# A change to a kernel

A Trainium2 kernel in Tile for eight cores. Each change is traced through the code before it is run; then its result is given, and at the end why.

## The inputs

From the reference program:

~~~python
kernel_name = 'mk_macaron_d1_jaxref_r8_394cdf'
~~~

The reference program's inputs, by name, type and shape, before any split over the cores:

~~~text
L0_attn_x: bfloat16 [8, 512, 256]
L0_attn_Wq: bfloat16 [256, 2048]
L0_attn_bq: bfloat16 [2048]
L0_attn_Wk: bfloat16 [256, 512]
L0_attn_bk: bfloat16 [512]
L0_attn_Wv: bfloat16 [256, 512]
L0_attn_bv: bfloat16 [512]
L0_attn_Wo: bfloat16 [2048, 256]
L0_attn_bo: bfloat16 [256]
L0_ffn_weight: bfloat16 [256, 256]
L0_ffn_bias: bfloat16 [256]
L0_ffn_ln_gamma: bfloat16 [256]
L0_ffn_ln_beta: bfloat16 [256]
~~~

## The kernel

This version passes the check below.

~~~python
import numpy as np
import ml_dtypes
import concourse.bass as bass
from concourse import mybir
from concourse.bass_isa import ReduceOp
from concourse.libnrt import Fabric, PhysicalAddress
from concourse.replica_groups import logical_to_physical_core_id
F32 = mybir.dt.float32
BF16 = mybir.dt.bfloat16
ACT = mybir.ActivationFunctionType
ALU = mybir.AluOpType
AX = mybir.AxisListType
S, E, NQ, NKV, HD = 512, 256, 16, 4, 128
WIN = 64
EPS = 1e-5
ENG = {mybir.EngineType.PE, mybir.EngineType.Activation, mybir.EngineType.DVE}
FT = True
REDO = (mybir.EngineType.PE, mybir.EngineType.Activation, mybir.EngineType.DVE, mybir.EngineType.Pool)
LOW, HIGH = 2.0 ** -49, 2.0 ** 56
GROUPS = [list(range(8))]
def input_shard_spec():
    return {"L0_attn_x": (("core_a", "core_b", "hbm"), None, None)}
def _tables():
    half = HD // 2
    freqs = 1.0 / 10000.0 ** (2.0 * np.arange(half, dtype=np.float64) / HD)
    ang = freqs[:, None] * np.arange(S, dtype=np.float64)[None, :]
    cos, sin = np.cos(ang), np.sin(ang)
    c2 = np.repeat(cos, 2, 0)
    s2 = np.repeat(sin, 2, 0)
    s2[1::2] *= -1.0
    kk = np.arange(128)[:, None]
    r = np.arange(64)[None, :]
    band = ((kk >= r) & (kk <= r + WIN)).astype(np.float64)
    first = band * (kk >= 64)
    masks = np.concatenate([first, band, band, band, band], 1)
    ident = np.eye(128)
    swap = np.zeros((128, 128))
    for p in range(128):
        swap[p ^ 1, p] = 1.0
    addm = np.where(masks[:, :320] > 0, 0.0, -1e30)
    return np.concatenate([c2, s2, masks, ident, swap, addm], 1).astype(ml_dtypes.bfloat16)
T_COS, T_SIN, T_MASK, T_ID, T_SW, T_ADD, T_N = 0, 512, 1024, 1344, 1472, 1600, 1920
def kernel(tc, ins, outs):
    nc = tc.nc
    out = outs[0]
    x_in = ins["L0_attn_x"]
    tabs_d = nc.inline_tensor(_tables(), name="tabs")
    from contextlib import ExitStack
    with ExitStack() as es:
        wp = es.enter_context(tc.sbuf_pool(name="weights", bufs=1))
        ap_ = es.enter_context(tc.sbuf_pool(name="acts", bufs=1))
        rp = es.enter_context(tc.sbuf_pool(name="rot", bufs=3))
        ps = es.enter_context(tc.psum_pool(name="psum", bufs=2))
        x_sb = wp.tile([128, 4, 256], BF16, name="x_sb")
        xr = x_in[0].rearrange("(i p) e -> p i e", p=128)
        fw = wp.tile([128, 2, 256], BF16, name="fw")
        tabs = wp.tile([128, T_N], BF16, name="tabs_sb")
        rows = wp.tile([20, 128], BF16, name="rows")
        gb = wp.tile([4, 128], BF16, name="gb")
        brow = wp.tile([1, 256], BF16, name="brow")
        bo_bc = wp.tile([128, 256], BF16, name="bo_bc")
        bv_bc = wp.tile([128, 512], BF16, name="bv_bc")
        wq = wp.tile([128, 2, 2048], BF16, name="wq")
        wk = wp.tile([128, 2, 512], BF16, name="wk")
        wv = wp.tile([128, 2, 512], BF16, name="wv")
        wo = wp.tile([128, 16, 256], BF16, name="wo")
        nc.sync.dma_start(out=fw[:], in_=ins["L0_ffn_weight"].rearrange("(c p) i -> p c i", p=128))
        nc.scalar.dma_start(out=x_sb[:, 0:2, :], in_=xr[:, 0:2, :])
        nc.sync.dma_start(out=gb[0:2, :], in_=ins["L0_ffn_ln_gamma"].rearrange("(c p) -> c p", p=128))
        nc.sync.dma_start(out=gb[2:4, :], in_=ins["L0_ffn_ln_beta"].rearrange("(c p) -> c p", p=128))
        nc.scalar.preload_act_table_set("natural_log_exp_and_others")
        nc.sync.dma_start(out=brow[:], in_=ins["L0_ffn_bias"].rearrange("(c n) -> c n", c=1))
        nc.sync.dma_start(out=x_sb[:, 2:4, :], in_=xr[:, 2:4, :])
        nc.sync.dma_start(out=wk[:], in_=ins["L0_attn_Wk"].rearrange("(c p) n -> p c n", p=128))
        nc.sync.dma_start(out=rows[0:16, :], in_=ins["L0_attn_bq"].rearrange("(h d) -> h d", d=128))
        nc.sync.dma_start(out=rows[16:20, :], in_=ins["L0_attn_bk"].rearrange("(h d) -> h d", d=128))
        nc.sync.dma_start(out=tabs[:, 0:T_MASK], in_=tabs_d[:, 0:T_MASK])
        wq_r = ins["L0_attn_Wq"].rearrange("(c p) n -> p c n", p=128)
        nc.sync.dma_start(out=wq[:, :, 0:512], in_=wq_r[:, :, 0:512])
        nc.sync.dma_start(out=tabs[:, T_MASK:T_ADD], in_=tabs_d[:, T_MASK:T_ADD])
        nc.sync.dma_start(out=wv[:], in_=ins["L0_attn_Wv"].rearrange("(c p) n -> p c n", p=128))
        for g in range(1, 4):
            nc.sync.dma_start(out=wq[:, :, g * 512:(g + 1) * 512], in_=wq_r[:, :, g * 512:(g + 1) * 512])
        wo_r = ins["L0_attn_Wo"].rearrange("(h p) n -> p h n", p=128)
        for g in range(2):
            nc.sync.dma_start(out=wo[:, g * 8:(g + 1) * 8, :], in_=wo_r[:, g * 8:(g + 1) * 8, :])
        swap = tabs[:, T_SW:T_SW + 128]
        ones = wp.tile([128, 128], BF16, name="ones")
        nc.gpsimd.memset(ones[:], 1.0)
        idt = wp.tile([128, 128], BF16, name="idt")
        nc.gpsimd.affine_select(out=idt[:], in_=ones[:], pattern=[[-1, 128]], compare_op=ALU.is_equal, fill=0.0, base=0, channel_multiplier=1)
        ident = idt[:]
        onesf = wp.tile([128, 128], F32, name="onesf")
        nc.vector.memset(onesf[:], 1.0)
        e1 = wp.tile([128, 3], F32, name="e1")
        nc.vector.memset(e1[:, 2:3], 2.0 ** -63)
        nc.vector.memset(e1[:, 0:1], EPS * EPS)
        nc.vector.memset(e1[:, 1:2], EPS)
        ones32 = wp.tile([128, 32], BF16, name="ones32")
        nc.vector.memset(ones32[:], 1.0)
        half = wp.tile([1, 128], BF16, name="half")
        nc.vector.memset(half[:], 0.5)
        nc.gpsimd.dma_start(out=bv_bc[:], in_=ins["L0_attn_bv"][:].partition_broadcast(128))
        nc.gpsimd.dma_start(out=bo_bc[:], in_=ins["L0_attn_bo"][:].partition_broadcast(128))
        nc.gpsimd.dma_start(out=tabs[:, T_ADD:T_N], in_=tabs_d[:, T_ADD:T_N])
        x1 = ap_.tile([128, 4, 256], F32, name="x1")
        x1b = ap_.tile([128, 4, 256], F32, name="x1b")
        x2 = ap_.tile([128, 4, 256], F32, name="x2")
        x2b = ap_.tile([128, 4, 256], F32, name="x2b")
        x3 = ap_.tile([128, 4, 256], BF16, name="x3")
        recv = [ap_.tile([128, 7, 256], BF16, name=f"recv{t}") for t in range(4)]
        xnT = ap_.tile([128, 2, S], BF16, name="xnT")
        krot = ap_.tile([128, NKV, 64 + S], BF16, name="krot")
        ksw = ap_.tile([128, NKV, 64 + S], BF16, name="ksw")
        nc.gpsimd.memset(krot[:, :, 0:64], 0.0)
        nc.gpsimd.memset(ksw[:, :, 0:64], 0.0)
        v_al = ap_.tile([128, 4, 512], BF16, name="v_al")
        v_sh = ap_.tile([128, 4, 512], BF16, name="v_sh")
        nc.gpsimd.memset(v_sh[0:64, 0, :], 0.0)
        stats = ap_.tile([128, 12, 6], F32, name="stats")
        mv = ap_.tile([128, 12, 2], F32, name="mv")
        rstd = ap_.tile([128, 12, 2], F32, name="rstd")
        t1h = [ap_.tile([128, NKV, 4, 256], BF16, name=f"t1h{h}") for h in range(2)]
        t2h = [ap_.tile([128, NKV, 4, 256], BF16, name=f"t2h{h}") for h in range(2)]
        otf = ap_.tile([128, NQ, 256], BF16, name="otf")
        chk = ap_.tile([128, 24], F32, name="chk")
        good = ap_.tile([128, 24], F32, name="good")
        goodb = ap_.tile([128, 2], BF16, name="goodb")
        flag = ap_.tile([1, 2], mybir.dt.int32, name="flag")
        warm = wp.tile([128, 8], BF16, name="warm")
        nc.gpsimd.partition_broadcast(warm[:], ones32[0:1, 0:8])
        def stat(stage, src, t):
            k = stage * 4 + t
            nc.vector.bn_stats(stats[:, k, :], src[:, t, :])
            nc.vector.bn_aggr(mv[:, k, :], stats[:, k, :])
        def scale(stage, t, double):
            k = stage * 4 + t
            nc.scalar.activation(rstd[:, k, 0:1], mv[:, k, 1:2], ACT.Ln, bias=e1[:, 0:1] if double else e1[:, 1:2], scale=1.0 + EPS if double else 1.0)
            nc.scalar.activation(rstd[:, k, 1:2], rstd[:, k, 0:1], ACT.Exp, scale=-0.5)
        def xhat(stage, src, t):
            k = stage * 4 + t
            xh = rp.tile([128, 256], BF16, name="xh")
            nc.vector.tensor_scalar(out=xh[:], in0=src[:, t, :], scalar1=mv[:, k, 0:1], scalar2=rstd[:, k, 1:2], op0=ALU.subtract, op1=ALU.mult)
            return xh
        def tpose(xh, dst, ptag):
            tp = ps.tile([128, 2, 128], BF16, name="tp", tag=ptag)
            for c in range(2):
                nc.tensor.transpose(tp[:, c, :], xh[:, c * 128:(c + 1) * 128], ident)
            nc.scalar.copy(dst, tp[:])
        def ends(stage, tiles, double):
            k, n = stage * 4 + tiles[0], len(tiles)
            nc.scalar.activation(rstd[:, k:k + n, 0], mv[:, k:k + n, 1], ACT.Ln, bias=e1[:, 0:1] if double else e1[:, 1:2], scale=1.0 + EPS if double else 1.0)
            nc.scalar.activation(rstd[:, k:k + n, 1], rstd[:, k:k + n, 0], ACT.Exp, scale=-0.5)
        xT = ap_.tile([128, 2, S], BF16, name="xT")
        nrm = ap_.tile([128, 4], F32, name="nrm")
        asum = wp.tile([128, 2], F32, name="asum")
        junk = wp.tile([128, 256], BF16, name="junk")
        thr = wp.tile([128, 3], F32, name="thr")
        wraw = wp.tile([128, 2, 256], BF16, name="wraw")
        gbT = wp.tile([128, 4], F32, name="gbT")
        betaB = wp.tile([128, 2, 128], BF16, name="betaB")
        pos = wp.tile([128, 2, 256], BF16, name="pos")
        nwT = wp.tile([128, 2, 256], BF16, name="nwT")
        wT = wp.tile([128, 2, 256], BF16, name="wT")
        cs = wp.tile([128, 256], F32, name="cs")
        fb = wp.tile([128, 256], F32, name="fb")
        bT = wp.tile([128, 20], F32, name="bT")
        G, Bt = {}, {}
        def x_T(t):
            tpose(x_sb[:, t, :], xT[:, :, t * 128:(t + 1) * 128], "o")
        def shift(t):
            nc.vector.tensor_scalar(out=nrm[:, t:t + 1], in0=mv[:, t, 0:1], scalar1=rstd[:, t, 1:2], scalar2=-1.0, op0=ALU.mult, op1=ALU.mult)
        def fb_mm(dst, last=True):
            nc.tensor.matmul(dst, half[:], brow[:], start=last, stop=False)
            for c in range(2):
                nc.tensor.matmul(dst, betaB[:, c, :], nwT[:, c, :], start=False, stop=(c == 1))
        def rest(t):
            G[t] = ps.tile([128, 256], F32, name="g", tag="q")
            nc.tensor.matmul(G[t][:], ident, x_sb[:, t, :], start=True, stop=False)
            fb_mm(G[t][:], last=False)
        def base(t):
            Bt[t] = rp.tile([128, 256], F32, name="Bt")
            nc.vector.scalar_tensor_tensor(out=Bt[t][:], in0=cs[:], scalar=nrm[:, t:t + 1], in1=G[t][:], op0=ALU.mult, op1=ALU.add)
        def main(t):
            f = ps.tile([128, 256], F32, name="f", tag="s")
            for c in range(2):
                nc.tensor.matmul(f[:], xT[:, c, t * 128:(t + 1) * 128], wT[:, c, :], start=(c == 0), stop=(c == 1))
            return f
        def join(t, f):
            nc.vector.scalar_tensor_tensor(out=x1[:, t, :], in0=f[:], scalar=rstd[:, t, 1:2], in1=Bt[t][:], op0=ALU.mult, op1=ALU.add)
        with tc.manual_schedule(engines=ENG):
            nc.vector.tensor_reduce(out=asum[:, 0:1], in_=fw[:, 0, :], axis=AX.X, op=ALU.add, apply_absolute_value=True)
            nc.scalar.activation(junk[:], fw[:, 1, :], ACT.Abs, accum_out=asum[:, 1:2])
            wraw_ps = ps.tile([128, 2, 256], BF16, name="wraw_ps", tag="s")
            for ic in range(2):
                for oc in range(2):
                    nc.tensor.transpose(wraw_ps[:, ic, oc * 128:(oc + 1) * 128], fw[:, oc, ic * 128:(ic + 1) * 128], ident)
            nc.scalar.copy(wraw[:], wraw_ps[:])
            tot = ps.tile([128, 2], F32, name="tot", tag="m", bufs=1)
            nc.tensor.matmul(tot[:], onesf[:], asum[:], start=True, stop=True)
            stat(0, x_sb, 0)
            stat(0, x_sb, 1)
            nc.vector.tensor_reduce(out=thr[:, 2:3], in_=tot[:], axis=AX.X, op=ALU.add)
            nc.vector.tensor_scalar(out=thr[:, 0:1], in0=thr[:, 2:3], scalar1=0.5 / 65536.0, scalar2=0.5 * EPS, op0=ALU.mult, op1=ALU.add)
            nc.vector.tensor_scalar(out=thr[:, 1:2], in0=thr[:, 2:3], scalar1=-0.5 / 65536.0, scalar2=-0.5 * EPS, op0=ALU.mult, op1=ALU.add)
            x_T(0)
            x_T(1)
            ends(0, (0, 1), True)
            nc.vector.tensor_scalar(out=pos[:], in0=wraw[:], scalar1=thr[:, 0:1], scalar2=None, op0=ALU.is_gt)
            nc.vector.scalar_tensor_tensor(out=nwT[:], in0=wraw[:], scalar=thr[:, 1:2], in1=pos[:], op0=ALU.is_lt, op1=ALU.subtract)
            gb_ps = ps.tile([128, 4], BF16, name="gb_ps", tag="m", bufs=1)
            nc.tensor.transpose(gb_ps[:], gb[:], ident[0:4, 0:4])
            nc.scalar.mul(gbT[:], gb_ps[:], -0.5)
            for c in range(2):
                nc.scalar.mul(betaB[:, c, :], onesf[:], gbT[:, 2 + c:3 + c])
            for c in range(2):
                nc.vector.tensor_scalar_mul(wT[:, c, :], nwT[:, c, :], gbT[:, c:c + 1])
            rest(0)
            f0 = main(0)
            cs_ps = ps.tile([128, 256], F32, name="cs_ps", tag="w", bufs=1)
            for c in range(2):
                nc.tensor.matmul(cs_ps[:], ones[:], wT[:, c, :], start=(c == 0), stop=(c == 1))
            nc.scalar.copy(cs[:], cs_ps[:])
            rest(1)
            f1 = main(1)
            shift(0)
            shift(1)
            base(0)
            join(0, f0)
            stat(1, x1, 0)
            scale(1, 0, False)
            base(1)
            join(1, f1)
            xh0 = xhat(1, x1, 0)
            tpose(xh0, xnT[:, :, 0:128], "o")
            stat(1, x1, 1)
            scale(1, 1, False)
            x_T(2)
            x_T(3)
            bT_ps = ps.tile([128, 20], BF16, name="bT_ps", tag="m", bufs=1)
            nc.tensor.transpose(bT_ps[:], rows[:], ident[0:20, 0:20])
            nc.scalar.copy(bT[:], bT_ps[:])
            xh1 = xhat(1, x1, 1)
            tpose(xh1, xnT[:, :, 128:256], "o")
            stat(0, x_sb, 2)
            stat(0, x_sb, 3)
            ends(0, (2, 3), True)
        def fb_make():
            fb_ps = ps.tile([128, 256], F32, name="fb_ps", tag="w", bufs=1)
            fb_mm(fb_ps[:])
            nc.scalar.copy(fb[:], fb_ps[:])
        cos_t = tabs[:, T_COS:T_COS + S]
        sin_t = tabs[:, T_SIN:T_SIN + S]
        wq_v = wq[:].rearrange("p c (h d) -> p c h d", d=HD)
        wk_v = wk[:].rearrange("p c (h d) -> p c h d", d=HD)
        def proj(w, h0, bcol, dst, tsl):
            for hh in range(2):
                qp = ps.tile([128, 2, 256], F32, name="qp", tag="q")
                for j in range(2):
                    for c in range(2):
                        nc.tensor.matmul(qp[:, j, :], w[:, c, h0 + 2 * hh + j], xnT[:, c, tsl], start=(c == 0), stop=(c == 1))
                for j in range(2):
                    k = 2 * hh + j
                    nc.scalar.activation(dst[:, k, :], qp[:, j, :], ACT.Identity, bias=bT[:, bcol + k:bcol + k + 1])
        def k_proj(hf):
            tsl = slice(hf * 256, hf * 256 + 256)
            kr = rp.tile([128, NKV, 256], BF16, name="qa")
            proj(wk_v, 0, 16, kr, tsl)
            u1 = rp.tile([128, NKV, 256], BF16, name="t1")
            u2 = rp.tile([128, NKV, 256], BF16, name="t2")
            for kh in range(2):
                hs = slice(2 * kh, 2 * kh + 2)
                nc.vector.tensor_mul(u1[:, hs], kr[:, hs], cos_t[:, None, tsl].to_broadcast([128, 2, 256]))
                nc.vector.tensor_mul(u2[:, hs], kr[:, hs], sin_t[:, None, tsl].to_broadcast([128, 2, 256]))
            return u1, u2
        def k_rot(hf, u):
            u1, u2 = u
            t0 = hf * 256
            for kh in range(2):
                hs = slice(2 * kh, 2 * kh + 2)
                kp2 = ps.tile([128, 2, 256], F32, name="kp2", tag="q")
                nc.tensor.matmul(kp2[:], ident, u1[:, hs, :], start=True, stop=False)
                nc.tensor.matmul(kp2[:], swap, u2[:, hs, :], start=False, stop=True)
                nc.scalar.copy(krot[:, hs, 64 + t0:64 + t0 + 256], kp2[:])
                for a in range(2):
                    b = 1 - a
                    nc.sync.dma_start(out=ksw[a::2, hs, 64 + t0:64 + t0 + 256], in_=krot[b::2, hs, 64 + t0:64 + t0 + 256])
        def v_proj(t, ptag):
            vp = ps.tile([128, 512], F32, name="vp", tag=ptag)
            for c in range(2):
                nc.tensor.matmul(vp[:], xnT[:, c, t * 128:(t + 1) * 128], wv[:, c, :], start=(c == 0), stop=(c == 1))
            nc.vector.tensor_add(v_al[:, t, :], vp[:], bv_bc[:])
            nc.sync.dma_start(out=v_sh[64:128, t, :], in_=v_al[0:64, t, :])
            if t < 3:
                nc.sync.dma_start(out=v_sh[0:64, t + 1, :], in_=v_al[64:128, t, :])
        T, PP, R, O = {}, {}, {}, {}
        wacc = {}
        def q_proj(s):
            hf, kv = divmod(s, 4)
            tsl = slice(hf * 256, hf * 256 + 256)
            qa = rp.tile([128, 4, 256], BF16, name="qa")
            proj(wq_v, kv * 4, kv * 4, qa, tsl)
            T[s] = qa, t1h[hf][:, kv], t2h[hf][:, kv]
        def q_rot(s, which):
            tsl = slice(s // 4 * 256, s // 4 * 256 + 256)
            tab = sin_t if which else cos_t
            nc.vector.tensor_mul(T[s][1 + which], T[s][0][:], tab[:, None, tsl].to_broadcast([128, 4, 256]))
        def scores(s):
            hf, kv = divmod(s, 4)
            t0 = hf * 256
            _, t1, t2 = T.pop(s)
            P = PP[s] = rp.tile([128, 4, 4, 64], BF16, name="P")
            sps = []
            for bh in range(2):
                sp = ps.tile([128, 2, 256], F32, name="sp", tag="s")
                sps.append(sp)
                for j in range(2):
                    b = 2 * bh + j
                    kb = t0 + b * 64
                    nc.tensor.matmul(sp[:, j, :], krot[:, kv, kb:kb + 128], t1[:, :, b * 64:b * 64 + 64], start=True, stop=False)
                    nc.tensor.matmul(sp[:, j, :], ksw[:, kv, kb:kb + 128], t2[:, :, b * 64:b * 64 + 64], start=False, stop=True)
                nc.scalar.activation(P[:, 2 * bh:2 * bh + 2], sp[:].rearrange("p b (h q) -> p b h q", h=4), ACT.Exp, scale=HD ** -0.5,
                                     accum_out=chk[:, 2 * s + bh:2 * s + bh + 1])
        def mask(s, bh):
            hf, kv = divmod(s, 4)
            Pv = PP[s][:, 2 * bh:2 * bh + 2]
            m0 = T_MASK + 64 * (2 * bh + (1 if hf else 0))
            mk = tabs[:, m0:m0 + 128].rearrange("p (b q) -> p b q", b=2)[:, :, None, :].to_broadcast([128, 2, 4, 64])
            nc.vector.tensor_mul(Pv, Pv, mk)
        def sums(s):
            P = PP[s]
            sm = ps.tile([128, 256], F32, name="sm", tag="m", bufs=1)
            for b in range(4):
                nc.tensor.matmul(sm[32 * b:32 * b + 32, :], ones32[:], P[:, b], start=True, stop=True, tile_position=(0, 32 * b))
            R4 = rp.tile([128, 256], BF16, name="R4")
            lns = rp.tile([128, 256], F32, name="lns")
            nc.scalar.activation(lns[:], sm[:], ACT.Ln, bias=e1[:, 2:3])
            nc.scalar.activation(R4[:], lns[:], ACT.Exp, scale=-1.0, accum_out=chk[:, 16 + s:17 + s])
            Rb = R[s] = rp.tile([128, 4, 256], BF16, name="Rb")
            for b in range(4):
                nc.gpsimd.partition_broadcast(Rb[:, b, :], R4[32 * b:32 * b + 1, :])
        def av(s, bh):
            hf, kv = divmod(s, 4)
            P = PP[s]
            op = ps.tile([128, 2, 256], F32, name="op", tag="o")
            for j in range(2):
                b = 2 * bh + j
                gb_ = hf * 4 + b
                vt = v_al if gb_ % 2 else v_sh
                nc.tensor.matmul(op[:, j, :], vt[:, gb_ // 2, kv * 128:(kv + 1) * 128], P[:, b], start=True, stop=True)
            return op
        def normalize(s, bh, op):
            if bh == 0:
                O[s] = rp.tile([128, 4, 256], BF16, name="OT")
            ov = O[s][:, :, bh * 128:(bh + 1) * 128].rearrange("p h (b q) -> p b h q", b=2)
            nc.vector.tensor_mul(ov, op[:].rearrange("p b (h q) -> p b h q", h=4), R[s][:, 2 * bh:2 * bh + 2, :].rearrange("p b (h q) -> p b h q", h=4))
        def outp(s):
            hf, kv = divmod(s, 4)
            OT = O.pop(s)
            if kv == 0:
                wacc[hf] = ps.tile([128, 2, 256], F32, name="wacc", tag="w", bufs=1)
            w = wacc[hf]
            for j in range(2):
                for h in range(4):
                    nc.tensor.matmul(w[:, j, :], OT[:, h, j * 128:(j + 1) * 128], wo[:, kv * 4 + h, :],
                                     start=(kv == 0 and h == 0 and j == 0), stop=(kv == 3 and h == 3), skip_group_check=True)
        x2T = ap_.tile([128, 2, S], BF16, name="x2T")
        def end_a(hf, w=None):
            w = wacc[hf] if w is None else w
            for j in range(2):
                t = 2 * hf + j
                nc.vector.tensor_add(x2[:, t, :], w[:, j, :], x1b[:, t, :])
                stat(2, x2, t)
                scale(2, t, True)
        def end_b(hf):
            for j in range(2):
                t = 2 * hf + j
                tpose(xhat(2, x2, t), x2T[:, :, t * 128:(t + 1) * 128], "q")
                nc.vector.tensor_add(x2b[:, t, :], x2[:, t, :], fb[:])
        def end_c(hf):
            for j in range(2):
                t = 2 * hf + j
                f = ps.tile([128, 256], F32, name="f", tag="q")
                for c in range(2):
                    nc.tensor.matmul(f[:], x2T[:, c, t * 128:(t + 1) * 128], wT[:, c, :], start=(c == 0), stop=(c == 1))
                nc.vector.tensor_add(x3[:, t, :], f[:], x2b[:, t, :])
        def judge(hf):
            nc.vector.tensor_scalar(out=good[:, 12 * hf:12 * hf + 8], in0=chk[:, 8 * hf:8 * hf + 8], scalar1=HIGH, scalar2=None, op0=ALU.is_le)
            nc.vector.tensor_scalar(out=good[:, 12 * hf + 8:12 * hf + 12], in0=chk[:, 16 + 4 * hf:20 + 4 * hf], scalar1=1.0 / LOW, scalar2=None, op0=ALU.is_le)
            nc.vector.tensor_reduce(out=goodb[:, hf:hf + 1], in_=good[:, 12 * hf:12 * hf + 12], axis=AX.X, op=ALU.min)
        def verdict(hf):
            cnt = ps.tile([1, 1], F32, name="cnt", tag="m", bufs=1)
            nc.tensor.matmul(cnt[:], ones32[:, 0:1], goodb[:, hf:hf + 1], start=True, stop=True)
            nc.vector.tensor_copy(flag[0:1, hf:hf + 1], cnt[:])
        def repair(hf, ops=None):
            fl = nc.values_load(flag[0:1, hf:hf + 1], engines=REDO)
            with tc.If(fl < 128, preferred_fallthrough_block=FT):
                redo(hf, ops)
        def redo(hf, ops):
            t0 = hf * 256
            for kv in range(NKV):
                sf = rp.tile([128, 4, 4, 64], F32, name="sf", bufs=1)
                for bh in range(2):
                    sp = ps.tile([128, 2, 256], F32, name="spf", tag="s")
                    for j in range(2):
                        b = 2 * bh + j
                        kb = t0 + b * 64
                        nc.tensor.matmul(sp[:, j, :], krot[:, kv, kb:kb + 128], t1h[hf][:, kv, :, b * 64:b * 64 + 64], start=True, stop=False)
                        nc.tensor.matmul(sp[:, j, :], ksw[:, kv, kb:kb + 128], t2h[hf][:, kv, :, b * 64:b * 64 + 64], start=False, stop=True)
                    a0 = T_ADD + 64 * (2 * bh + (1 if hf else 0))
                    am = tabs[:, a0:a0 + 128].rearrange("p (b q) -> p b q", b=2)[:, :, None, :].to_broadcast([128, 2, 4, 64])
                    nc.vector.tensor_add(sf[:, 2 * bh:2 * bh + 2], sp[:].rearrange("p b (h q) -> p b h q", h=4), am)
                sf2 = sf[:].rearrange("p b h q -> p (b h q)")
                red = rp.tile([128, 1024], F32, name="red", bufs=1)
                nc.gpsimd.partition_all_reduce(red[:], sf2, 128, ReduceOp.max)
                nc.vector.tensor_tensor(out=sf2, in0=sf2, in1=red[:], op=ALU.subtract)
                nc.scalar.activation(sf2, sf2, ACT.Exp, scale=HD ** -0.5)
                nc.gpsimd.partition_all_reduce(red[:], sf2, 128, ReduceOp.add)
                nc.vector.reciprocal(red[:], red[:])
                pf = rp.tile([128, 4, 256], BF16, name="pf", bufs=1)
                nc.vector.tensor_mul(pf[:].rearrange("p b x -> p (b x)"), sf2, red[:])
                for bh in range(2):
                    last = hf == 1 and kv == 3
                    op = ops[bh] if last else ps.tile([128, 2, 256], F32, name="opf", tag="q")
                    for j in range(2):
                        b = 2 * bh + j
                        gb_ = hf * 4 + b
                        vt = v_al if gb_ % 2 else v_sh
                        nc.tensor.matmul(op[:, j, :], vt[:, gb_ // 2, kv * 128:(kv + 1) * 128], pf[:, b], start=True, stop=True)
                    if not last:
                        ov = otf[:, 4 * kv:4 * kv + 4, bh * 128:(bh + 1) * 128].rearrange("p h (b q) -> p b h q", b=2)
                        nc.scalar.copy(ov, op[:].rearrange("p b (h q) -> p b h q", h=4))
            if hf == 1:
                nc.vector.memset(R[7][:], 1.0)
            w = wacc[hf]
            nh = 12 if hf else 16
            for j in range(2):
                for h in range(nh):
                    nc.tensor.matmul(w[:, j, :], otf[:, h, j * 128:(j + 1) * 128], wo[:, h, :], start=(h == 0 and j == 0), stop=(hf == 0 and h == nh - 1), skip_group_check=True)
        def send(cc, t):
            for arm in tc.SwitchCoreId([mybir.EngineType.Pool], n=128):
                r = arm.logical % 8
                if r == 0:
                    if t == 0:
                        cc.wait_entry_barrier(synchronizes=[])
                    cc.wait_inc(cc.sems[t], 3 * 16 + 4 * 8, acquire=[recv[t][:]])
                    continue
                tgt = PhysicalAddress.from_phys(logical_to_physical_core_id(arm.logical - r))
                pa = arm.pa
                mask_ = Fabric.Trn2.get_dma_mask(pa.rid, int(pa.se_id), tgt.rid, int(tgt.se_id))
                cc.remote_dma(recv[t][:, r - 1, :], x3[:, t, :], remote_sem=cc.sems[t],
                              pid=tgt.pnc, routing_id=tgt.rid, dma_engine_mask=mask_)
        def store(pid, tiles):
            with tc.If(pid == 0):
                for t in tiles:
                    nc.sync.dma_start(out=out[0, t * 128:(t + 1) * 128, :], in_=x3[:, t, :])
                for t in tiles:
                    nc.sync.dma_start(out=out[1:8, t * 128:(t + 1) * 128, :].rearrange("r p e -> p r e"), in_=recv[t][:])
        u = k_proj(0)
        q_proj(0)
        k_rot(0, u)
        q_rot(0, 0)
        q_rot(0, 1)
        v_proj(0, "o")
        v_proj(1, "o")
        q_proj(1)
        for t in (0, 1):
            nc.vector.tensor_add(x1b[:, t, :], x1[:, t, :], bo_bc[:])
        q_rot(1, 0)
        q_rot(1, 1)
        fb_make()
        for t in (2, 3):
            rest(t)
            f = main(t)
            shift(t)
            base(t)
            join(t, f)
        for t in (2, 3):
            stat(1, x1, t)
            scale(1, t, False)
        hold, fl = {}, {}
        with tc.collective(replica_groups=GROUPS, shared_outs=[r[:] for r in recv], sems=4) as cc:
            for s in range(8):
                scores(s)
                if s >= 1:
                    ops = [av(s - 1, 0), av(s - 1, 1)]
                if s == 0:
                    for t in (2, 3):
                        tpose(xhat(1, x1, t), xnT[:, :, t * 128:(t + 1) * 128], "o")
                if s < 6:
                    q_proj(s + 2)
                for bh in range(2):
                    mask(s, bh)
                    if s >= 1:
                        normalize(s - 1, bh, ops[bh])
                if s == 0:
                    hold["u"] = k_proj(1)
                if s == 1:
                    k_rot(1, hold["u"])
                    for t in (2, 3):
                        v_proj(t, "o")
                if s == 5:
                    end_b(0)
                sums(s)
                if s < 6:
                    q_rot(s + 2, 0)
                    q_rot(s + 2, 1)
                if s == 2:
                    for t in (2, 3):
                        nc.vector.tensor_add(x1b[:, t, :], x1[:, t, :], bo_bc[:])
                if s == 5:
                    end_c(0)
                if s >= 1:
                    outp(s - 1)
                if s == 4:
                    judge(0)
                    verdict(0)
                    repair(0)
                    end_a(0)
            judge(1)
            ops = [av(7, 0), av(7, 1)]
            verdict(1)
            repair(1, ops)
            send(cc, 0)
            send(cc, 1)
            normalize(7, 0, ops[0])
            normalize(7, 1, ops[1])
            outp(7)
            end_a(1)
            end_b(1)
            end_c(1)
            send(cc, 2)
            send(cc, 3)
        pid = nc.sync.partition_id()
        store(pid, [0, 1])
        store(pid, [2, 3])
~~~

## The check

Each version is built for the chip and then run in the instruction-level simulator with its race detector on. The run must end, and the outputs must be finite and agree with the reference within bounds. A version can fail by a data race, a semaphore race, a deadlock, NaN or inf, wrong values, a read of memory that it has not written, or a refusal by the build. The simulator fills memory that was never written with NaN and refuses most reads of bytes that still belong to an earlier tile. Tile gives a tile its slot at its first write; tiles of one tag take their slots in the order in which the code first writes them, while other ready work may be reordered; a deadlock over slots is found when the kernel is built.

## Change 1, to the kernel above

~~~diff
--- before.py
+++ after.py
@@ -90,6 +90,8 @@
         idt = wp.tile([128, 128], BF16, name="idt")
         nc.gpsimd.affine_select(out=idt[:], in_=ones[:], pattern=[[-1, 128]], compare_op=ALU.is_equal, fill=0.0, base=0, channel_multiplier=1)
         ident = idt[:]
+        heat = wp.tile([128, 512], BF16, name="heat")
+        nc.vector.memset(heat[:], 0.0)
         onesf = wp.tile([128, 128], F32, name="onesf")
         nc.vector.memset(onesf[:], 1.0)
         e1 = wp.tile([128, 3], F32, name="e1")
@@ -188,67 +190,6 @@
             return f
         def join(t, f):
             nc.vector.scalar_tensor_tensor(out=x1[:, t, :], in0=f[:], scalar=rstd[:, t, 1:2], in1=Bt[t][:], op0=ALU.mult, op1=ALU.add)
-        with tc.manual_schedule(engines=ENG):
-            nc.vector.tensor_reduce(out=asum[:, 0:1], in_=fw[:, 0, :], axis=AX.X, op=ALU.add, apply_absolute_value=True)
-            nc.scalar.activation(junk[:], fw[:, 1, :], ACT.Abs, accum_out=asum[:, 1:2])
-            wraw_ps = ps.tile([128, 2, 256], BF16, name="wraw_ps", tag="s")
-            for ic in range(2):
-                for oc in range(2):
-                    nc.tensor.transpose(wraw_ps[:, ic, oc * 128:(oc + 1) * 128], fw[:, oc, ic * 128:(ic + 1) * 128], ident)
-            nc.scalar.copy(wraw[:], wraw_ps[:])
-            tot = ps.tile([128, 2], F32, name="tot", tag="m", bufs=1)
-            nc.tensor.matmul(tot[:], onesf[:], asum[:], start=True, stop=True)
-            stat(0, x_sb, 0)
-            stat(0, x_sb, 1)
-            nc.vector.tensor_reduce(out=thr[:, 2:3], in_=tot[:], axis=AX.X, op=ALU.add)
-            nc.vector.tensor_scalar(out=thr[:, 0:1], in0=thr[:, 2:3], scalar1=0.5 / 65536.0, scalar2=0.5 * EPS, op0=ALU.mult, op1=ALU.add)
-            nc.vector.tensor_scalar(out=thr[:, 1:2], in0=thr[:, 2:3], scalar1=-0.5 / 65536.0, scalar2=-0.5 * EPS, op0=ALU.mult, op1=ALU.add)
-            x_T(0)
-            x_T(1)
-            ends(0, (0, 1), True)
-            nc.vector.tensor_scalar(out=pos[:], in0=wraw[:], scalar1=thr[:, 0:1], scalar2=None, op0=ALU.is_gt)
-            nc.vector.scalar_tensor_tensor(out=nwT[:], in0=wraw[:], scalar=thr[:, 1:2], in1=pos[:], op0=ALU.is_lt, op1=ALU.subtract)
-            gb_ps = ps.tile([128, 4], BF16, name="gb_ps", tag="m", bufs=1)
-            nc.tensor.transpose(gb_ps[:], gb[:], ident[0:4, 0:4])
-            nc.scalar.mul(gbT[:], gb_ps[:], -0.5)
-            for c in range(2):
-                nc.scalar.mul(betaB[:, c, :], onesf[:], gbT[:, 2 + c:3 + c])
-            for c in range(2):
-                nc.vector.tensor_scalar_mul(wT[:, c, :], nwT[:, c, :], gbT[:, c:c + 1])
-            rest(0)
-            f0 = main(0)
-            cs_ps = ps.tile([128, 256], F32, name="cs_ps", tag="w", bufs=1)
-            for c in range(2):
-                nc.tensor.matmul(cs_ps[:], ones[:], wT[:, c, :], start=(c == 0), stop=(c == 1))
-            nc.scalar.copy(cs[:], cs_ps[:])
-            rest(1)
-            f1 = main(1)
-            shift(0)
-            shift(1)
-            base(0)
-            join(0, f0)
-            stat(1, x1, 0)
-            scale(1, 0, False)
-            base(1)
-            join(1, f1)
-            xh0 = xhat(1, x1, 0)
-            tpose(xh0, xnT[:, :, 0:128], "o")
-            stat(1, x1, 1)
-            scale(1, 1, False)
-            x_T(2)
-            x_T(3)
-            bT_ps = ps.tile([128, 20], BF16, name="bT_ps", tag="m", bufs=1)
-            nc.tensor.transpose(bT_ps[:], rows[:], ident[0:20, 0:20])
-            nc.scalar.copy(bT[:], bT_ps[:])
-            xh1 = xhat(1, x1, 1)
-            tpose(xh1, xnT[:, :, 128:256], "o")
-            stat(0, x_sb, 2)
-            stat(0, x_sb, 3)
-            ends(0, (2, 3), True)
-        def fb_make():
-            fb_ps = ps.tile([128, 256], F32, name="fb_ps", tag="w", bufs=1)
-            fb_mm(fb_ps[:])
-            nc.scalar.copy(fb[:], fb_ps[:])
         cos_t = tabs[:, T_COS:T_COS + S]
         sin_t = tabs[:, T_SIN:T_SIN + S]
         wq_v = wq[:].rearrange("p c (h d) -> p c h d", d=HD)
@@ -456,19 +397,91 @@
                     nc.sync.dma_start(out=out[0, t * 128:(t + 1) * 128, :], in_=x3[:, t, :])
                 for t in tiles:
                     nc.sync.dma_start(out=out[1:8, t * 128:(t + 1) * 128, :].rearrange("r p e -> p r e"), in_=recv[t][:])
-        u = k_proj(0)
-        q_proj(0)
-        k_rot(0, u)
-        q_rot(0, 0)
-        q_rot(0, 1)
-        v_proj(0, "o")
-        v_proj(1, "o")
+        def heat_pe(n, cols):
+            hp = ps.tile([128, 512], F32, name="hp", tag="w", bufs=1)
+            for _ in range(n):
+                nc.tensor.matmul(hp[:, 0:cols], heat[:, 0:128], heat[:, 0:cols], start=True, stop=True)
+        with tc.manual_schedule(engines=ENG):
+            heat_pe(5, 512)
+            nc.vector.tensor_reduce(out=asum[:, 0:1], in_=fw[:, 0, :], axis=AX.X, op=ALU.add, apply_absolute_value=True)
+            nc.scalar.activation(junk[:], fw[:, 1, :], ACT.Abs, accum_out=asum[:, 1:2])
+            wraw_ps = ps.tile([128, 2, 256], BF16, name="wraw_ps", tag="s")
+            for ic in range(2):
+                for oc in range(2):
+                    nc.tensor.transpose(wraw_ps[:, ic, oc * 128:(oc + 1) * 128], fw[:, oc, ic * 128:(ic + 1) * 128], ident)
+            nc.scalar.copy(wraw[:], wraw_ps[:])
+            tot = ps.tile([128, 2], F32, name="tot", tag="m", bufs=1)
+            nc.tensor.matmul(tot[:], onesf[:], asum[:], start=True, stop=True)
+            stat(0, x_sb, 0)
+            stat(0, x_sb, 1)
+            nc.vector.tensor_reduce(out=thr[:, 2:3], in_=tot[:], axis=AX.X, op=ALU.add)
+            nc.vector.tensor_scalar(out=thr[:, 0:1], in0=thr[:, 2:3], scalar1=0.5 / 65536.0, scalar2=0.5 * EPS, op0=ALU.mult, op1=ALU.add)
+            nc.vector.tensor_scalar(out=thr[:, 1:2], in0=thr[:, 2:3], scalar1=-0.5 / 65536.0, scalar2=-0.5 * EPS, op0=ALU.mult, op1=ALU.add)
+            x_T(0)
+            x_T(1)
+            ends(0, (0, 1), True)
+            nc.vector.tensor_scalar(out=pos[:], in0=wraw[:], scalar1=thr[:, 0:1], scalar2=None, op0=ALU.is_gt)
+            nc.vector.scalar_tensor_tensor(out=nwT[:], in0=wraw[:], scalar=thr[:, 1:2], in1=pos[:], op0=ALU.is_lt, op1=ALU.subtract)
+            gb_ps = ps.tile([128, 4], BF16, name="gb_ps", tag="m", bufs=1)
+            nc.tensor.transpose(gb_ps[:], gb[:], ident[0:4, 0:4])
+            nc.scalar.mul(gbT[:], gb_ps[:], -0.5)
+            for c in range(2):
+                nc.scalar.mul(betaB[:, c, :], onesf[:], gbT[:, 2 + c:3 + c])
+            for c in range(2):
+                nc.vector.tensor_scalar_mul(wT[:, c, :], nwT[:, c, :], gbT[:, c:c + 1])
+            shift(0)
+            shift(1)
+            for t in range(2):
+                G[t] = ps.tile([128, 256], F32, name="g", tag="q")
+                nc.tensor.matmul(G[t][:], ident, x_sb[:, t, :], start=True, stop=False)
+                nc.tensor.matmul(G[t][:], half[:], brow[:], start=False, stop=False)
+            heat_pe(4, 128)
+            for c in range(2):
+                nc.tensor.matmul(G[0][:], betaB[:, c, :], nwT[:, c, :], start=False, stop=(c == 1))
+            cs_ps = ps.tile([128, 256], F32, name="cs_ps", tag="w", bufs=1)
+            for c in range(2):
+                nc.tensor.matmul(cs_ps[:], ones[:], wT[:, c, :], start=(c == 0), stop=(c == 1))
+            nc.scalar.copy(cs[:], cs_ps[:])
+            f0 = main(0)
+            for c in range(2):
+                nc.tensor.matmul(G[1][:], betaB[:, c, :], nwT[:, c, :], start=False, stop=(c == 1))
+            f1 = main(1)
+            fb_ps = ps.tile([128, 256], F32, name="fb_ps", tag="w", bufs=1)
+            fb_mm(fb_ps[:])
+            base(0)
+            join(0, f0)
+            base(1)
+            stat(1, x1, 0)
+            scale(1, 0, False)
+            join(1, f1)
+            xh0 = xhat(1, x1, 0)
+            stat(1, x1, 1)
+            scale(1, 1, False)
+            heat_pe(4, 256)
+            tpose(xh0, xnT[:, :, 0:128], "o")
+            xh1 = xhat(1, x1, 1)
+            tpose(xh1, xnT[:, :, 128:256], "o")
+            bT_ps = ps.tile([128, 20], BF16, name="bT_ps", tag="m", bufs=1)
+            nc.tensor.transpose(bT_ps[:], rows[:], ident[0:20, 0:20])
+            nc.scalar.copy(bT[:], bT_ps[:])
+            nc.scalar.copy(fb[:], fb_ps[:])
+            stat(0, x_sb, 2)
+            stat(0, x_sb, 3)
+            u = k_proj(0)
+            x_T(2)
+            x_T(3)
+            q_proj(0)
+            k_rot(0, u)
+            ends(0, (2, 3), True)
+            q_rot(0, 0)
+            q_rot(0, 1)
+            v_proj(0, "o")
+            v_proj(1, "o")
         q_proj(1)
         for t in (0, 1):
             nc.vector.tensor_add(x1b[:, t, :], x1[:, t, :], bo_bc[:])
         q_rot(1, 0)
         q_rot(1, 1)
-        fb_make()
         for t in (2, 3):
             rest(t)
             f = main(t)
~~~

### Trace

1. The diff, hunk by hunk.
 - Hunk 1: new SBUF tile `heat` [128, 512] BF16 in `wp`, zeroed by VectorE.
 - Hunk 2: the `manual_schedule` block and `fb_make` are removed from their old place.
 - Hunk 3: `heat_pe(n, cols)` is added. It writes PSUM tile `hp` (tag "w", bufs=1).
 - Hunk 3: the block returns after `store` with three `heat_pe` calls. `G[0]` and `G[1]` are opened together (tag "q"), `shift` comes earlier, and `fb_ps` (tag "w") is filled inside the block with its copy to `fb` further down.
 - Hunk 3: `k_proj(0)`, `q_proj(0)`, `k_rot`, `q_rot`, `v_proj(0)` and `v_proj(1)` now lie inside the block.
 - Hunk 3: the later `fb_make()` call is gone.

2. `heat`. Is it written before it is read? `nc.vector.memset(heat[:], 0.0)` covers all 512 columns. `heat_pe` reads `heat[:, 0:128]` as stationary and `heat[:, 0:cols]` as moving, with cols 512, 128 and 256. Output [128, 512] F32 is 2048 bytes per partition, exactly one 2 KiB bank, and both operands are BF16 in SBUF. The tile adds 1 KiB per partition. Legal and written.

3. Names used in the moved block. `k_proj` needs `cos_t`, `sin_t` and `wk_v`, which are bound before the block's new place. `fb_mm`, `rest`, `main` and `join` are defined above. `bT` is read by `proj` as bias; `nc.scalar.copy(bT[:], bT_ps[:])` precedes `k_proj(0)`. `xnT[:, :, 0:256]` is filled by the `tpose` of xh0 and xh1, both before `k_proj(0)`. No unwritten read here.

4. `shift(0)` and `shift(1)` moved up. Each reads `mv[:, t, 0:1]` and `rstd[:, t, 1:2]`. `stat(0, x_sb, 0)`, `stat(0, x_sb, 1)` and `ends(0, (0, 1), True)` stand earlier. For tiles 2 and 3 the later loop calls `shift(t)` after `ends(0, (2, 3), True)`. `nrm` keeps its values.

5. Two open groups under tag "q". Could the start of `G[1]` clear the written-bits of `G[0]`? Each `g` tile is padded to its own bank, and tag "q" has two slots. The Trainium skill's PSUM page confines the clear of `first_mm` to the bank that holds the output. `G[0]` runs ident, half, betaB c=0, betaB c=1 with stop; `G[1]` does the same. Sums are intact.

6. Slots of tag "q" afterwards. `k_proj(0)` writes two `qp` tiles. The first needs `G[0]` released, by `base(0)`; the second needs `G[1]` released, by `base(1)`. Both reads stand before `k_proj(0)` on VectorE, and `G[1]` is complete well before. `q_proj(0)` and `k_rot` follow, each tile read by ScalarE shortly after its matmuls. No cycle.

7. Tag "s": `wraw_ps`, then f0, then f1. With two slots f1 waits for the copy of `wraw_ps`, which is far earlier. Tag "m": `tot` is read by `tensor_reduce` before `gb_ps`, which is read by `nc.scalar.mul(gbT...)` before `bT_ps`. Both close. Tag "o" holds `tp` tiles, each copied straight after its transposes, and then the `vp` tiles of `v_proj(0, "o")` and `v_proj(1, "o")`, each read by `nc.vector.tensor_add` straight after its matmuls.

8. Tag "w", bufs=1. First writes in the block, in code order, are:
 - hp#1 (`heat_pe(5, 512)`)
 - hp#2 (`heat_pe(4, 128)`)
 - `cs_ps`
 - `fb_ps`
 - hp#3 (`heat_pe(4, 256)`)

 hp#1 and hp#2 have no reader, so each slot frees after its last matmul. `cs_ps` frees at `nc.scalar.copy(cs[:], cs_ps[:])`, which stands before `fb_mm`, and that copy waits only for the two `cs_ps` matmuls. `fb_ps` can therefore be written.

9. hp#3: when does its slot free? The only reader of `fb_ps` is `nc.scalar.copy(fb[:], fb_ps[:])`. The order as written is:
 - PE: `fb_mm(fb_ps[:])`, `heat_pe(4, 256)`, xh0 transposes, xh1 transposes, `bT_ps` transpose.
 - ScalarE: Ln/Exp of `scale(1, 0, False)`, Ln/Exp of `scale(1, 1, False)`, copy of xh0's `tp` into `xnT[:, :, 0:128]`, copy of xh1's `tp`, copy of `bT`, copy of `fb`.

 The first matmul of hp#3 needs the one "w" slot, hence the `fb` copy. The `fb` copy stands on ScalarE behind xh0's `tp` copy. That copy needs `nc.tensor.transpose(tp[:, c, :], ...)`, which stands on PE behind hp#3. The chain closes on itself.

10. Can the engines reorder out of it? The block is under `tc.manual_schedule(engines=ENG)`, and ENG names PE, Activation and DVE, the engines in the cycle included, so the code's order is the issue order there. The Trainium skill's TensorE page gives PE's queue only the power to pull weight loads ahead of matmuls, with matmuls in program order; ScalarE is strict FIFO. Neither lets the transpose pass hp#3 or the `fb` copy pass xh0's copy. No second "w" slot exists: the `hp`, `cs_ps` and `fb_ps` allocations all say bufs=1. The dependency does not rest on timing.

11. Did the old code have this shape? There `fb_make` wrote `fb_ps` and copied it at once, with no other "w" tile between the write and the read. The fault comes from putting hp#3 between the two.

12. The rest. `k_rot(0, u)` still follows `k_proj(0)`; `v_proj` reads `wv` and `xnT`, written before; `end_b` reads `fb`, which would be written in the block. The collective, `send` and `store` lines are unchanged. No second fault appears.

13. Weighing. Steps 2 to 7 and 12 leave nothing open. Step 9 gives a certain cycle: hp#3 waits for the release of `fb_ps`, that release waits for the `fb` copy, which waits behind the xh0 copy, which waits behind hp#3. It involves slot allocation, so the build should find it before any value is computed. The one reservation is how strictly `manual_schedule` keeps the written order; a scheduler free to reorder could hoist the `fb` copy. The forecast is a deadlock.

Verdict before the run: it deadlocks (chance of passing: 5 in 100).

### Result

The version deadlocked.

~~~text
concourse.bass_interp.DeadlockException: Deadlock detected!
Tile hp_293 (needed by I-294, InstMatmult from kernel.py::403) is waiting for a slot of tag 'w' of pool 'psum' (bufs=1); all of that tag's slots are held by fb_ps_273.
If the tiles on a line above must be live at the same time, raise bufs= for their tag or give some of them another tag.
Core 0, ins I-295, InstMatmult from kernel.py::403 deadlocked waiting for instruction I-294, InstMatmult from kernel.py::403 to start in instruction I-295
Core 0, ins I-296, InstMatmult from kernel.py::403 deadlocked waiting for instruction I-295, InstMatmult from kernel.py::403 to start in instruction I-296
Core 0, ins I-299, InstMatmult from kernel.py::150 deadlocked waiting for instruction I-297, InstMatmult from kernel.py::403 to start in instruction I-299
Core 0, ins I-300, InstMatmult from kernel.py::150 deadlocked waiting for instruction I-299, InstMatmult from kernel.py::150 to start in instruction I-300
Core 0, ins I-301, InstTensorCopy from kernel.py::151 deadlocked waiting for instruction I-300, InstMatmult from kernel.py::150 to complete in instruction I-301
Core 0, ins I-301, InstTensorCopy from kernel.py::151 deadlocked waiting for instruction I-299, InstMatmult from kernel.py::150 to complete in instruction I-301
Core 0, ins I-305, InstMatmult from kernel.py::150 deadlocked waiting for instruction I-300, InstMatmult from kernel.py::150 to start in instruction I-305
Core 0, ins I-306, InstMatmult from kernel.py::150 deadlocked waiting for instruction I-299, InstMatmult from concourse/kernel
~~~

## Trying a fix

Step 9 found this cycle. In the message, hp_293 is hp#3, needed by I-294; fb_ps_273 holds the only "w" slot. I-299 and I-300 are xh0's transposes and I-301 their copy, which precedes the fb copy on ScalarE. The message is cut at I-306.

~~~diff
--- before.py
+++ after.py
@@ -449,4 +449,5 @@
             fb_ps = ps.tile([128, 256], F32, name="fb_ps", tag="w", bufs=1)
             fb_mm(fb_ps[:])
+            nc.scalar.copy(fb[:], fb_ps[:])
             base(0)
             join(0, f0)
@@ -465,5 +466,4 @@
             nc.tensor.transpose(bT_ps[:], rows[:], ident[0:20, 0:20])
             nc.scalar.copy(bT[:], bT_ps[:])
-            nc.scalar.copy(fb[:], fb_ps[:])
             stat(0, x_sb, 2)
             stat(0, x_sb, 3)
~~~

The fb copy now follows the cs copy on ScalarE and waits only for matmuls that stand before hp#3, so the one "w" slot is free for hp#3. None of those matmuls needs a later ScalarE result. PSUM stays at eight banks: two each for "s", "q" and "o", one each for "m" and "w". The other tags show no cycle. What remains is a second fault further on, in the enlarged scheduled block, that the build has not reached. Chance of passing: 90 in 100.

The patched version passed the check.

The run confirms that with the `fb` copy placed straight after `fb_mm(fb_ps[:])` the build gets past the slot wait and the outputs pass; the patched version was not run on a chip. The patch cures the fault for the check. It gives up the late place of the copy: the Ln of `scale(1, 0, False)` now follows it on ScalarE. By the code, a place just before `heat_pe(4, 256)` would also do.

## Why change 1 failed

The rule that decides the case is in the code and the message: a tag with `bufs=1` has one slot, and the next tile's first write waits for the last use of the tile before it. In a block that holds PE and Activation to the written order, that last use must not wait, by its data or by its place in an engine's order, for the next tile's first write or for work held behind that write. Before the change, `fb_make` copied `fb_ps` at once, with no other "w" tile in between.

On a chip. The build stops while the instructions are being ordered, so no program exists and nothing reaches a chip.

The trace in hindsight. The forecast of a deadlock was right, and by the real cause. Steps 8 to 10 decided it and hold: five "w" tiles of the block in code order, the third `hp` placed between `fb_ps` and its copy, and the listed engines held to the written order.

Step 13 left one doubt, that a scheduler might hoist the `fb` copy; the deadlock settles that this did not happen here. Step 10's reading of `manual_schedule` rested on its name and `ENG`, not on a printed rule. Step 12's finding of no second fault agrees with the pass of the patched version, which moves only the `fb` copy.

To carry over. When another tile is put into a `bufs=1` tag inside a manually ordered block, list that tag's tiles in code order and check that each one's last use can run without waiting for the next tile's first write or for anything held behind that write.
